# A change to a kernel

A Trainium2 kernel in raw Bass. Each change is traced through the code before it is run; then its result is given, and at the end why.

## The inputs

From the reference program:

~~~python
kernel_name = 'mk_recurrent_d1_jaxref_r4_ee35cf'
_drawn_inputs = setup_inputs
def setup_inputs(seed: int=0):
    np.random.seed(seed)
    _w = jnp.asarray
    def _L0_attn_setup():
        import jax, jax.numpy as jnp
        import numpy as np
        N_HEADS = 16
        ROPE_BASE = 10000.0
        def _rope(x):
            B, L, H, Dh = x.shape
            half = Dh // 2
            inv_freq = 1.0 / ROPE_BASE ** (jnp.arange(0, half, dtype=jnp.float32) / half)
            ang = jnp.arange(L, dtype=jnp.float32)[:, None] * inv_freq[None, :]
            cos = jnp.concatenate([jnp.cos(ang), jnp.cos(ang)], axis=-1).astype(x.dtype)
            sin = jnp.concatenate([jnp.sin(ang), jnp.sin(ang)], axis=-1).astype(x.dtype)
            cos = cos[None, :, None, :]
            sin = sin[None, :, None, :]
            x1, x2 = (x[..., :half], x[..., half:])
            rot = jnp.concatenate([-x2, x1], axis=-1)
            return x * cos + rot * sin
        key = jax.random.key(seed)
        k1, k2, k3 = jax.random.split(key, 3)
        B, L, D = (2, 512, 256)
        x = jax.random.normal(k1, (B, L, D), dtype=jnp.float32)
        w_qkv = jax.random.normal(k2, (3 * D, D), dtype=jnp.float32) * D ** (-0.5)
        w_out = jax.random.normal(k3, (D, D), dtype=jnp.float32) * D ** (-0.5)
        return {'x': x, 'w_qkv': w_qkv, 'w_out': w_out}
    _L0_attn_in = _L0_attn_setup()
    def _L0_ffn_setup():
        import jax, jax.numpy as jnp
        import numpy as np
        B, S, H, E, D = (4, 1024, 256, 8, 64)
        key = jax.random.key(seed)
        k0, k1, k2, k3, k4 = jax.random.split(key, 5)
        scale_h = 1.0 / np.sqrt(H)
        scale_d = 1.0 / np.sqrt(D)
        return {'x': jax.random.normal(k0, (B, S, H), dtype=jnp.float32), 'gate_w': jax.random.normal(k1, (E, H), dtype=jnp.float32) * scale_h, 'wg': jax.random.normal(k2, (E, H, D), dtype=jnp.float32) * scale_h, 'wu': jax.random.normal(k3, (E, H, D), dtype=jnp.float32) * scale_h, 'wd': jax.random.normal(k4, (E, D, H), dtype=jnp.float32) * scale_d}
    _L0_ffn_in = _L0_ffn_setup()
    _d = {'L0_attn_x': _L0_attn_in['x'], 'L0_attn_w_qkv': _L0_attn_in['w_qkv'], 'L0_attn_w_out': _L0_attn_in['w_out'], 'L0_ffn_gate_w': _L0_ffn_in['gate_w'], 'L0_ffn_wg': _L0_ffn_in['wg'], 'L0_ffn_wu': _L0_ffn_in['wu'], 'L0_ffn_wd': _L0_ffn_in['wd']}
    _x0 = _d['L0_attn_x']
    _d['L0_attn_x'] = jax.random.normal(jax.random.fold_in(jax.random.key(seed), 1), (2, 2048, 256), dtype=_x0.dtype)
    del _x0
    return _d
def setup_inputs(seed=0):
    import zlib
    import numpy as np
    out = dict(_drawn_inputs(seed))
    spreads = {}
    factors = {}
    for name, (base, spread) in spreads.items():
        noise = np.random.default_rng([zlib.crc32(name.encode()), seed]).standard_normal(out[name].shape)
        drawn = base * np.exp(spread * noise) if base else spread * noise
        out[name] = jnp.asarray(drawn.astype(out[name].dtype))
    for name, factor in factors.items():
        out[name] = (out[name] * factor).astype(out[name].dtype)
    return out
~~~

## The kernel

This version passes the check below. Parts that the changes do not touch are left out, as marked.

~~~python
import concourse.bass as bass
from concourse import mybir
from contextlib import ExitStack
def layer_kernel(nc, x_in, w_in, wout_in, wg_in, wu_in, wd_in, rope_in, ident_in, rank_in, out):
    F32, BF16, F32R = mybir.dt.float32, mybir.dt.bfloat16, mybir.dt.float32r
    ALU, ACT, AX = mybir.AluOpType, mybir.ActivationFunctionType, mybir.AxisListType
    B, L, D = 2, 2048, 256
    H, DH = 16, 16
    E, DE = 8, 64
    P = 128
    NT = B * L // P
    GT = 4
    NG = NT // GT
    W = GT * P
    KC = D // P
    KB = L // P
# ... lines 17 to 28 left out
    FB = 3
# ... lines 30 to 33 left out
    NPART = 2
    KR = 3 * DH
    KS = KR + NPART
    ABASE = 64
    HM = 2 * KC
    NM = NPART * HM
    NH = B * H
    QT = L // W
    SCALE = DH ** -0.5
    EPS = 1e-5
    NC = B * KC
    NR = 4
    CP = NH // 2 // NC
    LOADS = 6
    CUTS = 4
    NBB = 3
    PVB = 3
    AB = 4
# ... lines 52 to 55 left out
    with ctx:
        def sb(name, shape, dt=F32):
            return ctx.enter_context(nc.sbuf_tensor(name, shape, dt))
        def sem(name):
            return ctx.enter_context(nc.semaphore(name))
        parts_d = nc.dram_tensor("parts_d", (NPART, 2, B * D, L), F32, kind="Internal").ap()
        onum_d = nc.dram_tensor("onum_d", (B * D, L), F32, kind="Internal").ap()
        orec_d = nc.dram_tensor("orec_d", (NH, L), F32, kind="Internal").ap()
        xs_d = nc.dram_tensor("xs_d", (NF * P, D), F32, kind="Internal").ap()
        ys_d = nc.dram_tensor("ys_d", (NF * P, D), F32, kind="Internal").ap()
        x_sb = sb("x_sb", [P, NT, D])
        v_sb = sb("v_sb", [P, NT, D])
        gate = sb("gate", [P, NT, D])
        turn = sb("turn", [P, NT, 2 * DH])
        ident = sb("ident", [P, P])
# ... lines 71 to 76 stand in the diff
        table_in = sb("table_in", [P, 3])
        qs = [sb(f"qs{i}", [P, L]) for i in range(2)]
        ks = [sb(f"ks{i}", [P, L]) for i in range(2)]
        ARENA = 18800
        arena = sb("arena", [P, ARENA])
        at = [0]
        def cut(shape, dt=F32):
# ... lines 84 to 87 left out
            flat = arena[:, at[0]:at[0] + words]
            at[0] += words
            assert at[0] <= ARENA
# ... lines 91 to 96 left out
        w_sb = cut([KC, QK + VG])
        xnT = [cut([KC, W]) for _ in range(2)]
# ... lines 99 to 104 left out
        rope = cut([NT, 3 * DH // 2])
        GROUPS_END = at[0]
        at[0] = 0
        onum = cut([NC, L])
        orec = cut([L])
        HEADS_AT = at[0]
        assert HEADS_AT >= GROUPS_END
        at[0] = 0
        wgu = cut([KC, E, 2 * DE])
        wd2 = cut([E, D])
        xs = [cut([FG, D]) for _ in range(XR)]
        xsT = [cut([KC, P]) for _ in range(2)]
# ... lines 117 to 121 left out
        assert at[0] <= HEADS_AT
        at[0] = HEADS_AT
# ... lines 124 to 126 left out
        mrow = cut([NPART * KB])
        spread = [cut([L // P]) for _ in range(2)]
        wo_sb = cut([KC, D])
        res_at = at[0]
        prob = [cut([L]) for _ in range(2)]
        pst = [prob[i].rearrange("p (m t) -> p m t", m=NM) for i in range(2)]
        after_prob, at[0] = at[0], res_at
        res = [cut([2, D]) for _ in range(NR)]
        assert at[0] <= after_prob
        at[0] = after_prob
        vst = [cut([KB, 32]) for _ in range(2)]
        osb = [cut([W]) for _ in range(2)]
        zeros_at = at[0]
        zeros = cut([ZR, D])
        after_zeros, at[0] = at[0], zeros_at
# ... lines 142 to 148 left out
        assert at[0] <= after_zeros
        at[0] = after_zeros
# ... lines 151 to 161 left out
        ps = ctx.enter_context(nc.psum_tensor("ps", [P, 8, 512], F32))
        def bank_b(i):
            return ps[:, i, :].bitcast(BF16)
        x_loaded = [sem(f"x_loaded{i}") for i in range(len(XCUT) - 1)]
        first_loaded = sem("first_loaded")
# ... lines 167 to 209 left out
        first_ones = sem("first_ones")
# ... lines 211 to 213 left out
        a_loaded = [sem(f"a_loaded{i}") for i in range(2)]
        half_loaded = sem("half_loaded")
        e_scored = sem("e_scored")
        e_reduced = sem("e_reduced")
        a_scored = [sem(f"a_scored{i}") for i in range(2)]
        a_reduced = [sem(f"a_reduced{i}") for i in range(2)]
# ... lines 220 to 227 stand in the diff
        o_stored = [sem(f"o_stored{i}") for i in range(2)]
        spread_in = [sem(f"spread_in{i}") for i in range(2)]
        rec_ready = [sem(f"rec_ready{i}") for i in range(2)]
# ... lines 231 to 245 stand in the diff
        from_one = [*pv_done, *exp_done, *o_out, *o_stored, *a_reduced, *spread_in, *rec_stored]
# ... lines 247 to 257 stand in the diff
            for i, (q_part, k_part) in enumerate(((0, 0), (0, 1), (1, 0))):
                at = base + i * DH
                eng.dma_start(qstack[at:at + DH, cols], parts_d[q_part, 0, rows, cols]).then_inc(done, 16)
                eng.dma_start(kstack[at:at + DH, cols], parts_d[k_part, 1, rows, cols]).then_inc(done, 16)
        @block.sync
        def _(sp):
            for i, (lo, hi) in enumerate(zip(XCUT, XCUT[1:])):
                sp.dma_start(x_sb[:, lo:hi, :], x_v[:, lo:hi, :]).then_inc(x_loaded[i], 16)
# ... lines 266 to 270 left out
            for p in range(NT // 2):
                b, t = divmod(p, KB // 2)
                sp.wait_ge(pt_out, 2 * p + 2)
                for m in range(NPART * 2):
                    a, qk = divmod(m, 2)
                    sp.dma_start(parts_d[a, qk, b * D:(b + 1) * D, t * 2 * P:(t + 1) * 2 * P].rearrange(
                        "(c p) t -> p c t", p=P),
                        pst[p % 2][:, m * KC:(m + 1) * KC, :]).then_inc(parts_stored[p % 2], 16)
                for i in range(2 * p, min(2 * p + 2, NF // ZR)):
                    clear_rows(i)
# ... lines 281 to 287 stand in the diff
                    for i in range(2):
                        sp.wait_ge(parts_stored[i], PSTORES * NT // 8)
                    stack_loads(sp, 0, qs[0], ks[0], ABASE, a_loaded[0], slice(L // 2, L))
                    stack_loads(sp, 0, qs[0], ks[0], 0, loaded[0], slice(L // 2, L))
                if p == NT // 4 + 1:
                    stack_loads(sp, 1, qs[1], ks[1], ABASE, a_loaded[1])
                if p == NT // 4 + 2:
                    stack_loads(sp, 1, qs[1], ks[1], 0, loaded[1])
            def load_a(head, s):
                stack_loads(sp, head, qs[s], ks[s], ABASE, a_loaded[s])
            def load(head, s):
                stack_loads(sp, head, qs[s], ks[s], 0, loaded[s])
            def shift(head, s):
                sp.wait_ge(mrow_ready, head + 1)
# ... lines 302 to 307 stand in the diff
                sp.dma_start(spread[s], osb[s][0:P:32, :]).then_inc(spread_in[s], 16)
                for c in range(QT):
                    sp.dma_start(onum_d[bass.ds(head * DH, DH), c * W:(c + 1) * W],
                                 osb[s][32 * c + 1:32 * c + 1 + DH, :]).then_inc(o_stored[s], 16)
            def store_inverse(head, s, pi):
# ... lines 313 to 318 stand in the diff
                if m:
                    sp.wait_ge(chunk_weighed, m)
                for s in range(2):
                    sp.wait_ge(o_stored[s], past(16 * QT * (m * CP + p1)))
                sp.dma_start(onum[rows, m, :], onum_d[m * P + rows.start:m * P + rows.stop, :]).then_inc(chunk_loaded, 16)
                for s in range(2):
                    sp.wait_ge(rec_stored[s], past(16 * (m * CP + p1)))
                src = orec_d[heads, :].unsqueeze(1).to_broadcast([(p1 - p0) * 2, DH, L])
                sp.dma_start(orec[rows, :], src).then_inc(chunk_loaded, 16)
# ... lines 328 to 341 left out
            def load_experts():
                sp.wait_ge(won_ready, 1)
                for k in range(KC):
                    for i, src in enumerate((wg_in, wu_in)):
                        sp.dma_start(wgu[:, k, :, i * DE:(i + 1) * DE],
                                     src[:, k, :].rearrange("p (e f) -> p e f", f=DE)).then_inc(expert_weights, 16)
# ... lines 348 to 355 left out
            def pair(pi, between=None):
                for s in range(2):
                    n = pi * 2 + s
                    known = isinstance(n, int)
                    if not known or n + 1 < NH:
                        shift(n + 1, 1 - s)
                    if not known or n + 3 < NH:
                        sp.wait_ge(a_scored[1], n * KB + KB)
# ... lines 364 to 374 stand in the diff
            sp.wait_ge(rows_sorted, 16 * NT)
            for g in range(XR):
                load_sorted(g)
            pair(FB - 1, experts)
            for m in range(NC):
                peeled = 2 * (m == NC - 1)
                with sp.Fori(max(m * CP, FB), (m + 1) * CP - peeled) as pi:
                    pair(pi)
                if m == 0:
                    for i in range(XR):
                        sp.wait_ge(y_stored[i], 16 * len(range(i, NF // FG, XR)))
                if not peeled:
                    load_chunk(m, 0, CP)
# ... lines 388 to 394 stand in the diff
        @block.scalar
        def _(act):
            for dst, src in ((ident[:], ident_in), (w_sb, w_in)):
                act.dma_start(dst, src).then_inc(first_loaded, 16)
            for dst, src in ((rope, rope_in), (rank[:], rank_in)):
                act.dma_start(dst, src).then_inc(weights_loaded, 16)
            act.dma_start(wo_sb, wout_in).then_inc(wo_loaded, 16)
            def root(k):
                ts = slice(XCUT[k], XCUT[k + 1])
# ... lines 404 to 416 left out
            def xt_copy(n, i):
# ... lines 418 to 420 left out
                nc.scalar.copy(xnT[n % 2][:, :, i * 2 * P:(i + 1) * 2 * P],
                               ps[:, 4, :].rearrange("p (k t) -> p k t", k=KC)).then_inc(xt_out, 1)
            def qkv_copy(t):
# ... lines 424 to 427 left out
                nc.scalar.copy(qk_s[t % GT], ps[:, o, :])
                nc.scalar.copy(v_sb[:, t:t + 1, :], ps[:, o + 1, 0:D].unsqueeze(1))
                nc.scalar.copy(logits[:, t, :], ps[:, o + 1, D:VG]).then_inc(qkv_out, 1)
            def high_part(t):
# ... lines 432 to 435 left out
                nc.scalar.copy(pst[p % 2][:, 0:HM, half * P:(half + 1) * P].bitcast(F32R),
                               ps[:, 5, :].rearrange("p (m t) -> p m t", m=HM)).then_inc(hi_out, 1)
# ... lines 438 to 459 left out
            def sums_out(s, pi):
                act.wait_ge(pv_done[1], past(pi * KB + (s + 1) * NB2))
                act.wait_ge(spread_in[s], past(pi * 16))
                act.wait_ge(o_stored[s], past(pi * (16 * QT)))
                nc.scalar.copy(osb[s], ps[:, PVB, :]).then_inc(o_out[s], 1)
            def turned_out(i):
# ... lines 466 to 468 left out
                nc.scalar.copy(xsT[i % 2], ps[:, AB, 0:D].rearrange("p (k t) -> p k t", k=KC)).then_inc(xs_out, 1)
            def experts():
                sums_out(1, FB - 1)
                turned_out(0)
                for i in range(NF + 2):
                    if i + 1 < NF:
                        turned_out(i + 1)
                    if i < NF:
# ... lines 477 to 479 left out
                        nc.scalar.activation(hr[i % 2], ps[:, AB + 1 + i % 2, 0:DE], ACT.Relu).then_inc(relu_done, 1)
                    if i >= 2:
# ... lines 482 to 484 left out
                            act.wait_ge(y_stored[g % XR], g // XR * 16)
                        nc.scalar.activation(ysb[g % XR][:, z, :], ps[:, AB + 3, 0:D], ACT.Silu).then_inc(y_out, 1)
                act.wait_ge(xs_out, NF)
                nc.scalar.activation(xsT[0][:, 0, 0:1], xsT[0][:, 0, 0:1], ACT.Exp)
            def exps(pi, s, first):
# ... lines 490 to 496 stand in the diff
                        if isinstance(pi, int) and pi == 0 and s == 0 and kb == 0 and c == 2:
                            act.wait_ge(counts_done, 1)
                            nc.scalar.copy(counts, ps[:, PVB, 0:2 * E]).then_inc(counts_out, 1)
                        if kb == 0 and c == QT - 1 and not first:
                            sums_out(1 - s, pi - 1 + s)
            exps(0, 0, True)
            exps(0, 1, False)
            for pi in range(1, FB):
                for s in range(2):
                    exps(pi, s, False)
# ... lines 507 to 515 stand in the diff
                act.dma_start(out_v[:, 2 * n:2 * n + 2, :], res[n % NR]).then_inc(res_stored[n % NR], 16)
            for i in range(NR):
                act.wait_ge(res_stored[i], 16 * B * ENDT // NR)
        @block.vector
        def _(dve):
            base, count = [0], [0]
            def link(ins, wait=True):
                count[0] += 1
                ins.then_inc(dve_step, 1)
                if wait:
                    dve.wait_ge(dve_step, base[0] + count[0])
            def statistics(lo, hi):
                for t in range(lo, hi):
                    nc.vector.bn_stats(stats[:, t, :], x_sb[:, t, :]).then_inc(stats_done, 1)
            def moments(k):
                ts = slice(XCUT[k], XCUT[k + 1])
                dve.wait_ge(stats_done, ts.stop)
                link(nc.vector.tensor_tensor(mean[:, ts], stats[:, ts, 1], stats[:, ts, 4], ALU.add))
                link(nc.vector.tensor_scalar(mean[:, ts], mean[:, ts], 0.5, None, ALU.mult))
                link(nc.vector.tensor_tensor(tmp[:, 0, ts], stats[:, ts, 1], stats[:, ts, 4], ALU.subtract))
                link(nc.vector.tensor_tensor(tmp[:, 0, ts], tmp[:, 0, ts], tmp[:, 0, ts], ALU.mult))
                link(nc.vector.tensor_tensor(tmp[:, 1, ts], stats[:, ts, 2], stats[:, ts, 5], ALU.add))
                link(nc.vector.tensor_scalar(tmp[:, 1, ts], tmp[:, 1, ts], 1.0 / D, EPS, ALU.mult, ALU.add))
                nc.vector.scalar_tensor_tensor(out=tmp[:, 2, ts], in0=tmp[:, 0, ts], scalar=0.25, in1=tmp[:, 1, ts],
                                               op0=ALU.mult, op1=ALU.add).then_inc(var_ready, 1)
            def inverse(k):
                ts = slice(XCUT[k], XCUT[k + 1])
                dve.wait_ge(std_ready, k + 1)
                link(nc.vector.reciprocal(rstd[:, ts], tmp[:, 3, ts]))
                nc.vector.scalar_tensor_tensor(out=shift_x[:, ts], in0=mean[:, ts], scalar=-1.0, in1=rstd[:, ts],
                                               op0=ALU.mult, op1=ALU.mult).then_inc(norm_ready, 1)
            dve.wait_ge(counters_set, 1)
            nc.vector.memset(table_in[:, 0:1], 0.0).then_inc(table_set, 1)
            for k in range(2):
# ... lines 550 to 553 left out
                if k == 0:
                    for j in range(GT):
                        ins = nc.vector.tensor_scalar(gate[:, j, :], x_sb[:, j, :], mean[:, j:j + 1], rstd[:, j:j + 1],
                                                      ALU.subtract, ALU.mult)
# ... lines 558 to 565 left out
            def rotate(t):
                heads = QK // DH
# ... lines 568 to 570 left out
                full = [P, heads, 2, DH]
                nc.vector.tensor_tensor(rab[t % 2].rearrange("p (h w d) -> p h w d", w=2, d=DH),
                                        qk_s[t % GT].rearrange("p (h o d) -> p h o d", o=1, d=DH).to_broadcast(full),
                                        turn[:, t:t + 1, :].rearrange("p o (w d) -> p o w d", w=2).to_broadcast(full),
                                        ALU.mult).then_inc(rotated, 1)
            def low_part(t):
                dve.wait_ge(hi_out, t + 1)
                p, half = divmod(t, 2)
                here = slice(half * P, (half + 1) * P)
                nc.vector.tensor_tensor(pst[p % 2][:, HM:NM, here].bitcast(F32R),
                                        ps[:, 5, :].rearrange("p (m t) -> p m t", m=HM),
                                        pst[p % 2][:, 0:HM, here], ALU.subtract).then_inc(pt_out, 1)
            def reduce_early(n, t, u):
                dve.wait_ge(e_scored, n + 1)
                nc.vector.tensor_reduce(most[0][:, t, u:u + 1], ps[:, 6:8, :], AX.XY, ALU.max).then_inc(e_reduced, 1)
# ... lines 586 to 609 left out
            def reduce(t, head_slot, tile, u):
                dve.wait_ge(a_scored[u], t + (1 - KB))
                nc.vector.tensor_reduce(most[head_slot][:, tile, u:u + 1], ps[:, AB + 2 * u:AB + 2 + 2 * u, :], AX.XY,
                                        ALU.max).then_inc(a_reduced[u], 1)
            def cut_maxima(k, head, head_slot, slot_before=None, uses=None):
                if k == 0:
                    if isinstance(head, int) and head == 0:
                        dve.wait_ge(e_reduced, NU)
                    else:
                        for u in range(2):
                            dve.wait_ge(a_reduced[u], past(head * KB))
                    link(nc.vector.tensor_reduce(best_m, most[head_slot], AX.X, ALU.max), wait=False)
                else:
                    dve.wait_ge(dve_step, base[0] + count[0])
                if k == 1:
                    link(nc.vector.tensor_copy(mpart[:, 0:KB].bitcast(F32R), best_m), wait=False)
# ... lines 626 to 628 left out
                elif k == 3:
                    if uses is not None:
                        dve.wait_ge(shift_loaded[slot_before], uses)
                    nc.vector.transpose(mrow, mpart).then_inc(mrow_ready, 1)
# ... lines 633 to 637 left out
            def choose():
# ... lines 639 to 644 left out
                nc.vector.tensor_tensor(won, hit, best_l.unsqueeze(2).to_broadcast(full), ALU.is_equal).then_inc(won_ready, 1)
# ... lines 646 to 662 left out
            def experts_of_tiles(k):
                end = ends[(E.bit_length() - 1) % 2][:, E:2 * E - 1]
                by_8 = expert_f.rearrange("p (g z) -> p g z", z=FP)
                if k == 0:
                    route(nc.vector.tensor_tensor(past_end, tile_no.unsqueeze(2).to_broadcast([P, NE, E - 1]),
                                                  end.unsqueeze(1).to_broadcast([P, NE, E - 1]), ALU.is_ge))
                elif k == 1:
                    route(nc.vector.tensor_reduce(expert_f, past_end, AX.X, ALU.add))
                elif k == 2:
                    route(nc.vector.tensor_tensor(by_8, by_8, places.unsqueeze(1).to_broadcast([P, NE // FP, FP]), ALU.mult))
# ... lines 673 to 676 left out
            base[0], count[0] = SETUP_STEPS, 0
# ... lines 678 to 684 left out
            assert count[0] == CUTS - 1
            def invert(s, n):
                dve.wait_ge(spread_in[s], past(n * 16))
                nc.vector.reciprocal(spread[s], spread[s]).then_inc(rec_ready[s], 1)
            def step(pi, last_pair, s, kb):
                g = pi * (2 * KB) + (s * KB + kb)
                ahead = kb + AHEAD - KB
                coming = not (last_pair and s == 1)
                if kb == 1 and s == 0 and isinstance(pi, int) and pi == 0:
                    assign()
                elif kb == 1 and isinstance(pi, int) and pi < FB:
                    experts_of_tiles(pi * 2 + s - 1)
                if kb == 4:
                    invert(1 - s, pi + s)
# ... lines 699 to 704 left out
            def pair(pi, last_pair):
                for s in range(2):
                    for kb in range(KB):
                        step(pi, last_pair, s, kb)
            def experts():
                for i in range(NF + 1):
                    if i < NF:
                        dve.wait_ge(relu_done, i + 1)
                        nc.vector.tensor_tensor(hu[i % 2], hr[i % 2], ps[:, AB + 1 + i % 2, DE:2 * DE], ALU.mult).then_inc(hu_ready, 1)
# ... lines 714 to 718 left out
                        nc.vector.tensor_tensor(inter[i % 2][:, 0:DE], hu[i % 2], hr[i % 2],
                                                ALU.mult).then_inc(inter_ready, 1)
                    if i >= 1:
# ... lines 722 to 724 left out
                        nc.vector.tensor_copy(interT[(i - 1) % 2], ps[:, PVB, 0:P]).then_inc(inter_out, 1)
            for pi in range(FB):
                base[0], count[0] = pi * (2 * (CUTS - 1)) + (SETUP_STEPS + CUTS - 1), 0
                pair(pi, False)
                assert count[0] == 2 * (CUTS - 1)
            experts()
            with dve.Fori(FB, NP - 1) as pi:
                base[0], count[0] = pi * (2 * (CUTS - 1)) + (SETUP_STEPS + CUTS - 1), 0
                pair(pi, False)
# ... lines 734 to 749 stand in the diff
                    if n >= NR:
                        dve.wait_ge(res_stored[n % NR], 16 * (n // NR))
                    link(nc.vector.tensor_tensor(res[n % NR], ps[:, n % 4, :].rearrange("p (t d) -> p t d", d=D),
                                                 gate[:, 2 * n:2 * n + 2, :], ALU.mult))
                    nc.vector.tensor_tensor(res[n % NR], res[n % NR], x_sb[:, 2 * n:2 * n + 2, :],
                                            ALU.add).then_inc(res_ready[n % NR], 1)
        @block.gpsimd
        def _(pool):
# ... lines 758 to 771 left out
            for z in range(FP):
                nc.gpsimd.memset(places[:, z:z + 1], float(E ** z))
            for i in range(2):
                nc.gpsimd.memset(held[i][:, 0:KB, :], 0.0)
            for s in range(2):
                ins = nc.gpsimd.memset(vst[s], 1.0)
# ... lines 778 to 785 stand in the diff
                nc.gpsimd.tensor_copy(turn[:, :, lo:lo + hd], rope[:, :, src:src + hd]).then_inc(turn_ready, 1)
            def add_turned(t):
                pool.wait_ge(rotated, t + 1)
                if t >= 2:
                    pool.wait_ge(pt_done, t - 1)
                turned = rab[t % 2].rearrange("p (h w a d) -> p h w a d", w=2, a=2, d=DH // 2)
                out = rq[t % 2].rearrange("p (h a d) -> p h a d", a=2, d=DH // 2)
                for a in range(2):
                    TT(out[:, :, a, :], turned[:, :, 0, a, :], turned[:, :, 1, 1 - a, :], ALU.add).then_inc(rope_done, 1)
# ... lines 795 to 809 left out
            def place(so_far):
                pool.wait_ge(off_ready, 1)
                full = [P, NT, E]
                step(TT(hit, so_far[:, KB:, :], off.unsqueeze(1).to_broadcast(full), ALU.add))
                step(TT(hit, hit, won, ALU.mult))
                for n in (4, 2):
                    step(TT(hit[:, :, 0:n], hit[:, :, 0:n], hit[:, :, n:2 * n], ALU.add))
                step(TT(pos_f.unsqueeze(2), hit[:, :, 0:1], hit[:, :, 1:2], ALU.add))
# ... lines 818 to 820 left out
            def scatter(lo, hi):
                for t in range(lo, hi):
# ... lines 823 to 826 left out
            def collect(lo, hi):
                if lo == 0:
# ... lines 829 to 831 left out
                for t in range(lo, hi):
# ... lines 833 to 836 left out
            def stage(b, j, s, pi):
                pool.wait_ge(o_out[s], past(pi))
                h = j * 2 + s
                pool.wait_ge(consts_ready, 1)
                nc.gpsimd.tensor_copy(vst[s][:, :, 1:1 + DH],
                                      v_sb[:, b * KB:(b + 1) * KB, bass.ds(h * DH, DH)]).then_inc(v_staged[s], 1)
            def weigh(m):
                pool.wait_ge(chunk_loaded, 16 * 2 * (m + 1))
                nc.gpsimd.tensor_tensor(onum[:, m, :], onum[:, m, :], orec, ALU.mult).then_inc(chunk_weighed, 1)
# ... lines 846 to 863 left out
            for pi in range(2, FB):
                for s in range(2):
                    stage(0, pi, s, pi)
            for s in range(2):
                stage(0, FB, s, FB)
            collect(0, SC)
            stage(0, FB + 1, 0, FB + 1)
            collect(SC, 2 * SC)
            stage(0, FB + 1, 1, FB + 1)
            collect(2 * SC, NT)
            for m in range(1, NC):
                b, first = divmod(m * CP, H // 2)
                skip = max(0, FB + 2 - m * CP)
                with pool.Fori(first + skip, first + CP) as j:
# ... lines 878 to 883 stand in the diff
            pe.wait_ge(first_loaded, 16 * 2)
            def turn_x(n, i):
                pe.wait_ge(xn_ready, n + 1)
                if n or i:
                    pe.wait_ge(xt_out, n * 2 + i)
                for j in range(2 * i, 2 * i + 2):
                    for k in range(KC):
                        last = nc.tensor.transpose(ps[:, 4, (2 * k + j % 2) * P:(2 * k + j % 2 + 1) * P],
                                                   gate[:, n * GT + j, k * P:(k + 1) * P], ident[:])
                last.then_inc(xt_done, 1)
            def qkv(t):
# ... lines 895 to 900 left out
                for k in range(KC):
                    xt = xnT[n % 2][:, k, j * P:(j + 1) * P]
                    nc.tensor.matmul(ps[:, o, :], xt, w_sb[:, k, 0:QK], start=(k == 0), stop=(k == KC - 1))
                    last = nc.tensor.matmul(ps[:, o + 1, 0:VG], xt, w_sb[:, k, QK:QK + VG],
                                            start=(k == 0), stop=(k == KC - 1))
                last.then_inc(qkv_done, 1)
            def turn_q(t):
# ... lines 908 to 910 left out
                for q in range(HM):
                    last = nc.tensor.transpose(ps[:, 5, q * P:(q + 1) * P], rq[t % 2][:, q * P:(q + 1) * P], ident[:])
                last.then_inc(pt_done, 1)
            def score_early(n, t, u):
# ... lines 915 to 921 left out
                for h, base in enumerate((ABASE, 0)):
                    last = nc.tensor.matmul(ps[:, 6 + h, :], qs[0][base:base + KR, t * P:(t + 1) * P].bitcast(F32R),
                                            ks[0][base:base + KR, (2 * u + h) * W:(2 * u + h + 1) * W].bitcast(F32R),
# ... lines 925 to 947 left out
            def score_a(t, head_slot, tile, c):
                u, half = divmod(c, 2)
                if half == 0:
                    pe.wait_ge(a_reduced[u], past(t - KB))
                ins = nc.tensor.matmul(ps[:, AB + c, :], qs[head_slot][ABASE:ABASE + KR, tile * P:(tile + 1) * P].bitcast(F32R),
                                       ks[head_slot][ABASE:ABASE + KR, c * W:(c + 1) * W].bitcast(F32R), start=True, stop=True)
# ... lines 954 to 970 stand in the diff
                                            prob[kb % 2][:, c * W + lo:c * W + hi],
                                            start=(kb == 0 and half == 0), stop=(kb == KB - 1 and half == 1))
                if half:
                    last.then_inc(pv_done[kb % 2], 1)
            pe.wait_ge(pt_out, NT)
# ... lines 976 to 978 left out
            for t in range(KB, AHEAD):
                if t == AHEAD - 1:
                    pe.wait_ge(loaded[0], 16 * LOADS)
                    pe.wait_ge(shift_loaded[0], 64)
                    for c in range(QT - 1):
                        score(0, 0, 0, c)
                for c in range(QT):
                    score_a(t, t // KB, t % KB, c)
            pe.wait_ge(own_ready, 1)
            nc.tensor.matmul(ps[:, PVB, 0:E], before_b[:], own_b, start=True, stop=True)
            nc.tensor.matmul(ps[:, PVB, E:2 * E], ones_b[:], own_b, start=True, stop=True).then_inc(counts_done, 1)
            pe.wait_ge(counts_out, 1)
            score(0, 0, 0, QT - 1)
            def pair(pi, last_pair, hold=False):
                for s in range(2):
                    for kb in range(KB):
                        held_back = hold and s == 1 and kb == KB - 1
                        g = pi * (2 * KB) + (s * KB + kb)
                        ahead = kb + AHEAD - KB
                        with_a = not last_pair or (s == 0 and ahead < KB)
                        with_b = not (last_pair and s == 1 and kb == KB - 1)
                        a_slot = (s + 1 + ahead // KB) % 2
                        b_slot, b_pi = (s, pi) if kb < KB - 1 else (1 - s, pi + s)
                        if with_a and ahead % KB == 0:
# ... lines 1003 to 1009 stand in the diff
                            if with_a:
                                score_a(g + AHEAD, a_slot, ahead % KB, c)
                            if c % 2:
                                weigh_values(pi, s, kb, c // 2)
            def turn_sorted(i):
# ... lines 1015 to 1019 left out
                for k in range(KC):
                    last = nc.tensor.transpose(ps[:, AB, k * P:(k + 1) * P], xs[g % XR][:, z, k * P:(k + 1) * P], ident[:])
                last.then_inc(xs_turned, 1)
            def experts():
# ... lines 1024 to 1026 left out
                for u in range(2):
                    pe.wait_ge(a_reduced[u], past(FB * 2 * KB + AHEAD - KB))
                pe.wait_ge(o_out[1], past(FB))
# ... lines 1030 to 1036 left out
                for i in range(NF + 2):
                    if i + 1 < NF:
                        turn_sorted(i + 1)
                    if i < NF:
# ... lines 1041 to 1045 left out
                        for k in range(KC):
                            last = nc.tensor.matmul(ps[:, AB + 1 + i % 2, 0:2 * DE], xsT[i % 2][:, k, :],
                                                    wgu[:, k, bass.ds(which[i], 1), :], start=(k == 0), stop=(k == KC - 1))
                        last.then_inc(hid_done, 1)
                    if 1 <= i <= NF:
# ... lines 1051 to 1053 left out
                        nc.tensor.transpose(ps[:, PVB, 0:P], inter[(i - 1) % 2], ident[:]).then_inc(inter_turned, 1)
                    if i >= 2:
# ... lines 1056 to 1058 left out
                        nc.tensor.matmul(ps[:, AB + 3, 0:D], interT[(i - 2) % 2], wd2[:, bass.ds(which.pop(i - 2), 1), :],
# ... lines 1060 to 1063 left out
            for pi in range(FB):
                pair(pi, False, hold=(pi == FB - 1))
            experts()
            score(FB, 0, 0, QT - 1)
            for pi in range(FB, NP - 1):
                pair(pi, False)
            pair(NP - 1, True)
            for b in range(B):
                for i in range(ENDT):
                    n = b * ENDT + i
# ... lines 1074 to 1083 stand in the diff
                        pe.wait_ge(res_ready[n % 4], n // 4)
                    for t in range(2):
                        for k in range(KC):
                            last = nc.tensor.matmul(ps[:, i % 4, t * D:(t + 1) * D],
                                                    onum[:, b * KC + k, (2 * i + t) * P:(2 * i + t + 1) * P], wo_sb[:, k, :],
                                                    start=(k == 0), stop=(k == KC - 1))
                    last.then_inc(proj_done, 1)
def kernel(L0_attn_x, L0_attn_w_qkv, L0_attn_w_out, L0_ffn_gate_w, L0_ffn_wg, L0_ffn_wu, L0_ffn_wd):
# ... lines 1092 to 1095 left out
    def rows(a):
# ... lines 1097 to 1103 left out
    arrays = {
        "x": x,
        "w": rows(np.concatenate([np.asarray(L0_attn_w_qkv), np.asarray(L0_ffn_gate_w)], axis=0).T),
        "wout": rows(np.asarray(L0_attn_w_out).T),
        "wg": rows(np.asarray(L0_ffn_wg).transpose(1, 0, 2).reshape(d, e * f)),
        "wu": rows(np.asarray(L0_ffn_wu).transpose(1, 0, 2).reshape(d, e * f)),
        "wd": rows(np.asarray(L0_ffn_wd).reshape(e * f, d)),
        "rope": np.tile(rows(table), (1, x.shape[0], 1)),
        "ident": np.eye(128, dtype=np.float32),
# ... lines 1113 to 1116 left out
    for name, a in arrays.items():
        feed[f"in_{name}"] = a
        args.append(nc.dram_tensor(f"in_{name}", a.shape, mybir.dt.from_np(a.dtype), kind="ExternalInput").ap())
    args.append(nc.dram_tensor("out", x.shape, mybir.dt.float32, kind="ExternalOutput").ap())
# ... lines 1121 to 1123 left out
~~~

## The check

Each version is built for the chip and then run in the instruction-level simulator with its race detector on. The run must end, and the outputs must be finite and agree with the reference within bounds. A version can fail by a data race, a semaphore race, a deadlock, NaN or inf, wrong values, a read of memory that it has not written, or a refusal by the build. The simulator fills memory that was never written with NaN and refuses most reads of bytes that still belong to an earlier tile. The race detector takes semaphore waits and drains, with what follows from them, as order. Queue order serves between TensorE's matmuls and transposes, except in the row-tile case below; on another engine it does not order a compute instruction's write after an earlier compute instruction's read, whatever the distance. It also counts as data races, when nothing orders them, two engines on one PSUM bank and 32-partition quadrant, reads included; two matmuls from different row tiles of one tiling mode into one bank and quadrant; and two Pool instructions in which different Q7 cores both read or both write the same 16 partitions, the cores being counted from each operand's start partition. A wait on an engine's compute instruction covers its earlier compute instructions. Most reads of SBUF or PSUM bytes last written under another tensor's name are refused, padding included.

## Change 1, to the kernel above

~~~diff
--- before.py
+++ after.py
@@ -71,6 +71,7 @@
         before_b = sb("before_b", [P, P], BF16)
         ones_b = sb("ones_b", [P, P], BF16)
         rank = sb("rank", [P, E])
+        sum_rows = sb("sum_rows", [P, P])
         mean = sb("mean", [P, NT])
         rstd = sb("rstd", [P, NT])
         shift_x = sb("shift_x", [P, NT])
@@ -220,8 +221,8 @@
         mrow_ready = sem("mrow_ready")
         shift_loaded = [sem(f"shift_loaded{i}") for i in range(2)]
         loaded = [sem(f"loaded{i}") for i in range(2)]
-        scored = [sem(f"scored{i}") for i in range(NBB)]
-        exp_done = [sem(f"exp_done{i}") for i in range(NBB)]
+        scored = [sem(f"scored{i}") for i in range(8)]
+        exp_done = [sem(f"exp_done{i}") for i in range(8)]
         pv_done = [sem(f"pv_done{i}") for i in range(2)]
         v_staged = [sem(f"v_staged{i}") for i in range(2)]
         o_out = [sem(f"o_out{i}") for i in range(2)]
@@ -231,15 +232,25 @@
         rec_stored = [sem(f"rec_stored{i}") for i in range(2)]
         chunk_loaded = sem("chunk_loaded")
         chunk_weighed = sem("chunk_weighed")
-        normed = sem("normed")
+        last_weighed = sem("last_weighed")
+        last_stored = sem("last_stored")
+        sums_spread = sem("sums_spread")
+        sum_rows_ready = sem("sum_rows_ready")
         proj_done = sem("proj_done")
         res_ready = [sem(f"res_ready{i}") for i in range(NR)]
         res_stored = [sem(f"res_stored{i}") for i in range(NR)]
         PSTORES = 16 * NPART * 2
         NW = 2
         NP = NH // 2
-        BUSES = [[len(range((i - s) % NBB, KB * QT, NBB)) for i in range(NBB)] for s in range(2)]
-        PAIR_BUSES = [BUSES[0][i] + BUSES[1][i] for i in range(NBB)]
+        BENDS = (28,)
+        def banks_of_pair():
+            oldest_first, banks = list(range(NBB)), []
+            for n in range(2 * KB * QT):
+                banks.append(oldest_first.pop(1 if n in BENDS else 0))
+                oldest_first.append(banks[-1])
+            return banks
+        BANKS = banks_of_pair()
+        PAIR_BUSES = [BANKS.count(i) for i in range(NBB)]
         NB2 = KB // 2
         ENDT = KB // 2
         SETUP_STEPS = 7 * (len(XCUT) - 1)
@@ -247,11 +258,20 @@
         counters_set = sem("counters_set")
         def past(n):
             return n + 1
-        def b_bank(s, kb, c):
-            return (kb * QT + c + s) % NBB
+        def place_in_pair(s, kb, c):
+            return (s * KB + kb) * QT + c
+        LAST_BANKS = [(4, 5, 6, 7, 0, 1, 2)[n % 7] for n in range(KB * QT)]
+        def last_head(pi, s):
+            return isinstance(pi, int) and pi == NP - 1 and s == 1
+        def b_bank(pi, s, kb, c):
+            return LAST_BANKS[kb * QT + c] if last_head(pi, s) else BANKS[place_in_pair(s, kb, c)]
         def b_before(pi, s, kb, c):
-            bank = b_bank(s, kb, c)
-            return pi * PAIR_BUSES[bank] + (s * BUSES[0][bank] + (kb * QT + c) // NBB)
+            bank = b_bank(pi, s, kb, c)
+            if last_head(pi, s):
+                pairs, now = (NP - 1) * BANKS.count(bank), BANKS[:KB * QT] + LAST_BANKS[:kb * QT + c]
+            else:
+                pairs, now = pi * PAIR_BUSES[bank], BANKS[:place_in_pair(s, kb, c)]
+            return pairs + now.count(bank)
         block = ctx.enter_context(nc.Block())
         def stack_loads(eng, head, qstack, kstack, base, done, cols=slice(0, L)):
             rows = bass.ds(head * DH, DH)
@@ -281,7 +301,7 @@
                 if p == NT // 8 - 1:
                     for i in range(2):
                         sp.wait_ge(parts_stored[i], PSTORES * NT // 16)
-                    sp.wait_ge(first_ones, 2)
+                    sp.wait_ge(first_ones, 4)
                     for base in (ABASE, 0):
                         stack_loads(sp, 0, qs[0], ks[0], base, half_loaded, slice(0, L // 2))
                 if p == NT // 4 - 1:
@@ -302,6 +322,9 @@
                 for q in range(4):
                     sp.dma_start(qs[s][KR:KS, :].rearrange("a (t q i) -> a t q i", q=4, i=32)[:, :, q, :],
                                  mrow[32 * q:32 * (q + 1), :]).then_inc(shift_loaded[s], 16)
+                    if isinstance(head, int) and head == NH - 1:
+                        sp.dma_start(qs[s][ABASE + KR:ABASE + KS, :].rearrange("a (t q i) -> a t q i", q=4, i=32)[:, :, q, :],
+                                     mrow[32 * q:32 * (q + 1), :]).then_inc(shift_loaded[s], 16)
             def store_sums(head, s, pi):
                 sp.wait_ge(o_out[s], past(pi + 1))
                 sp.wait_ge(rec_stored[s], past(pi * 16))
@@ -313,6 +336,18 @@
                 sp.wait_ge(rec_ready[s], pi + 1 + s)
                 sp.dma_start(orec_d[bass.ds(head, 1), :].rearrange("h (c t) -> (h c) t", t=L // P),
                              spread[s]).then_inc(rec_stored[s], 16)
+            def store_last():
+                sp.wait_ge(last_weighed, 1)
+                for c in range(QT):
+                    sp.dma_start(onum[P - DH:P, NC - 1, c * W:(c + 1) * W],
+                                 osb[1][32 * c + 1:32 * c + 1 + DH, :]).then_inc(last_stored, 16)
+            def load_head(head, s):
+                rows, m = slice(P - 2 * DH, P - DH), NC - 1
+                sp.wait_ge(o_stored[s], past(16 * QT * NP))
+                sp.dma_start(onum[rows, m, :], onum_d[head * DH:(head + 1) * DH, :]).then_inc(chunk_loaded, 16)
+                sp.wait_ge(rec_stored[s], past(16 * NP))
+                src = orec_d[head:head + 1, :].unsqueeze(1).to_broadcast([1, DH, L])
+                sp.dma_start(orec[rows, :], src).then_inc(chunk_loaded, 16)
             def load_chunk(m, p0, p1):
                 rows = slice(p0 * 2 * DH, p1 * 2 * DH)
                 heads = slice((m * CP + p0) * 2, (m * CP + p1) * 2)
@@ -364,11 +399,16 @@
                         load_a(n + 3, 1 - s)
                     if between and s:
                         between()
+                    if known and n == NH - 1:
+                        store_last()
+                        continue
                     store_sums(n, s, pi)
                     if not known or n + 2 < NH:
-                        sp.wait_ge(scored[b_bank(s, KB - 1, QT - 1)], b_before(pi, s, KB - 1, QT - 1) + 1)
+                        sp.wait_ge(scored[b_bank(pi, s, KB - 1, QT - 1)], b_before(pi, s, KB - 1, QT - 1) + 1)
                         load(n + 2, s)
                     store_inverse(n, s, pi)
+                    if known and n == NH - 2:
+                        load_head(n, s)
             for pi in range(FB - 1):
                 pair(pi)
             load_experts()
@@ -388,7 +428,6 @@
             pair(NP - 2)
             load_chunk(NC - 1, 0, CP - 1)
             pair(NP - 1)
-            load_chunk(NC - 1, CP - 1, CP)
             for n in range(1, B * ENDT, 2):
                 sp.wait_ge(res_ready[n % NR], n // NR + 1)
                 sp.dma_start(out_v[:, 2 * n:2 * n + 2, :], res[n % NR]).then_inc(res_stored[n % NR], 16)
@@ -490,7 +529,7 @@
                 for kb in range(KB):
                     act.wait_ge(pv_done[kb % 2], past(pi * KB + (s * NB2 + kb // 2)))
                     for c in range(QT):
-                        bank = b_bank(s, kb, c)
+                        bank = b_bank(pi, s, kb, c)
                         act.wait_ge(scored[bank], b_before(pi, s, kb, c) + 1)
                         nc.scalar.activation(prob[kb % 2][:, c * W:(c + 1) * W], ps[:, bank, :], ACT.Exp,
                                              scale=SCALE).then_inc(exp_done[bank], 1)
@@ -507,9 +546,11 @@
             experts()
             exps(FB, 0, True)
             exps(FB, 1, False)
-            with act.Fori(FB + 1, NP) as pi:
+            with act.Fori(FB + 1, NP - 1) as pi:
                 for s in range(2):
                     exps(pi, s, False)
+            for s in range(2):
+                exps(NP - 1, s, False)
             sums_out(1, NP - 1)
             for n in range(0, B * ENDT, 2):
                 act.wait_ge(res_ready[n % NR], n // NR + 1)
@@ -734,16 +775,14 @@
                 assert count[0] == 2 * (CUTS - 1)
             base[0], count[0] = (NP - 1) * (2 * (CUTS - 1)) + (SETUP_STEPS + CUTS - 1), 0
             pair(NP - 1, True)
-            invert(1, NP)
             base[0], count[0] = base[0] + count[0], 0
+            dve.wait_ge(sums_spread, 1)
+            link(nc.vector.reciprocal(prob[1][:, 0:W], ps[:, AB, :]))
+            dve.wait_ge(o_out[1], past(NP))
+            nc.vector.tensor_tensor(osb[1], osb[1], prob[1][:, 0:W], ALU.mult).then_inc(last_weighed, 1)
             for b in range(B):
                 for i in range(ENDT):
                     n = b * ENDT + i
-                    if n == ENDT // 2:
-                        dve.wait_ge(chunk_loaded, 16 * 2 * (NC + 1))
-                        for t in range(QT):
-                            sl = onum[:, NC - 1, t * W:(t + 1) * W]
-                            nc.vector.tensor_tensor(sl, sl, orec[:, t * W:(t + 1) * W], ALU.mult).then_inc(normed, 1)
                     if n == 0:
                         dve.wait_ge(gate_ready, 16 * NT)
                     dve.wait_ge(proj_done, n + 1)
@@ -778,8 +817,11 @@
             ins.then_inc(consts_ready, 1)
             pool.wait_ge(consts_ready, 1)
             for i in range(2):
-                nc.gpsimd.memset(ks[i][32:64, :], -1.0).then_inc(first_ones, 1)
-            pool.wait_ge(first_ones, 2)
+                for lo in (32, ABASE + 32):
+                    nc.gpsimd.memset(ks[i][lo:lo + 32, :], -1.0).then_inc(first_ones, 1)
+            pool.wait_ge(first_ones, 4)
+            nc.gpsimd.tensor_copy(sum_rows[:].rearrange("p (c i) -> p c i", i=32),
+                                  ident[:, 0:P:32].unsqueeze(2).to_broadcast([P, QT, 32])).then_inc(sum_rows_ready, 1)
             pool.wait_ge(weights_loaded, 16 * NW)
             hd = DH // 2
             for lo, src in ((0, 0), (hd, 0), (2 * hd, hd), (3 * hd, 2 * hd)):
@@ -878,6 +920,9 @@
                     for s in range(2):
                         stage(b, j, s, j + b * (H // 2))
                 weigh(m - 1)
+            pool.wait_ge(chunk_loaded, 16 * 2 * (NC + 1))
+            nc.gpsimd.tensor_tensor(onum[0:P - DH, NC - 1, :], onum[0:P - DH, NC - 1, :], orec[0:P - DH, :],
+                                    ALU.mult).then_inc(chunk_weighed, 1)
         @block.tensor
         def _(pe):
             pe.wait_ge(counters_set, 1)
@@ -954,17 +999,20 @@
                 if half:
                     ins.then_inc(a_scored[u], 1)
             def score(pi, s, kb, c):
-                bank = b_bank(s, kb, c)
+                bank = b_bank(pi, s, kb, c)
                 pe.wait_ge(exp_done[bank], past(b_before(pi, s, kb, c)))
-                nc.tensor.matmul(ps[:, bank, :], ks[s][0:KS, kb * P:(kb + 1) * P].bitcast(F32R),
-                                 qs[s][0:KS, c * W:(c + 1) * W].bitcast(F32R), start=True, stop=True).then_inc(scored[bank], 1)
+                if last_head(pi, s) and kb * QT + c < QT:
+                    pe.wait_ge(a_reduced[c // 2], past(NH * KB - KB))
+                at = ABASE if last_head(pi, s) and c % 2 else 0
+                nc.tensor.matmul(ps[:, bank, :], ks[s][at:at + KS, kb * P:(kb + 1) * P].bitcast(F32R),
+                                 qs[s][at:at + KS, c * W:(c + 1) * W].bitcast(F32R), start=True, stop=True).then_inc(scored[bank], 1)
             def weigh_values(pi, s, kb, half):
                 if kb == 0 and half == 0:
                     pe.wait_ge(v_staged[s], pi + 1)
                     pe.wait_ge(o_out[1 - s], past(pi + s))
                 if half == 0:
                     for c in range(1, QT):
-                        pe.wait_ge(exp_done[b_bank(s, kb, c)], past(b_before(pi, s, kb, c) + 1))
+                        pe.wait_ge(exp_done[b_bank(pi, s, kb, c)], past(b_before(pi, s, kb, c) + 1))
                 lo, hi = half * W // 2, (half + 1) * W // 2
                 for c in range(QT):
                     last = nc.tensor.matmul(ps[32 * c:32 * (c + 1), PVB, lo:hi], vst[s][:, kb, :],
@@ -1003,7 +1051,7 @@
                             pe.wait_ge(a_loaded[a_slot], (pi + 2) * (16 * LOADS))
                         if with_b and kb == KB - 1:
                             pe.wait_ge(loaded[b_slot], (pi + 1 + s) * (16 * LOADS))
-                            pe.wait_ge(shift_loaded[b_slot], (pi + 1 + s) * 64)
+                            pe.wait_ge(shift_loaded[b_slot], (pi + 1 + s) * 64 + 64 * last_head(b_pi, b_slot))
                         for c in range(QT):
                             if with_b and not (held_back and c == QT - 1):
                                 score(b_pi, b_slot, (kb + 1) % KB, c)
@@ -1074,10 +1122,14 @@
                     if n == 0:
                         pe.wait_ge(wo_loaded, 16)
                     if i == 0:
-                        pe.wait_ge(chunk_weighed, min(KC * (b + 1), NC - 1))
-                        pe.wait_ge(a_reduced[0], past(NH * KB - KB))
-                    if b == B - 1:
-                        pe.wait_ge(normed, i // 2 + 1)
+                        pe.wait_ge(chunk_weighed, KC * (b + 1))
+                    if b == B - 1 and i == 0:
+                        pe.wait_ge(last_stored, 16 * QT)
+                    if n == 1:
+                        pe.wait_ge(o_out[1], past(NP))
+                        pe.wait_ge(sum_rows_ready, 1)
+                        pe.wait_ge(exp_done[AB], past(LAST_BANKS.count(AB)))
+                        nc.tensor.matmul(ps[:, AB, :], sum_rows[:], osb[1], start=True, stop=True).then_inc(sums_spread, 1)
                     if n == PVB:
                         pe.wait_ge(o_out[1], past(NP))
                     if n >= 4:
~~~

### Trace

1. Hunks in order.
- `sum_rows` [P,P] F32 is added to SBUF.
- `scored` and `exp_done` grow to 8 semaphores each.
- `normed` goes. `last_weighed`, `last_stored`, `sums_spread` and `sum_rows_ready` come.
- `BANKS` (bend at 28), `LAST_BANKS`, `b_bank` and `b_before` are rewritten.
- The `first_ones` wait becomes 4.
- `shift` also writes `qs[1]` rows 112:114 for head 31.
- `store_last` and `load_head` are new. The pair tail changes and the final `load_chunk` goes.
- `exps` takes the new banks, and its last pair is peeled.
- DVE's last inversion and `normed` products go. A reciprocal of bank AB and a product on `osb[1]` come.
- Pool writes `ks` rows 96:128, builds `sum_rows`, and weighs chunk 3 on 112 partitions.
- PE alternates row bases for the last head, and a spreading matmul is added at n=1.

2. Space. Bytes per partition: `x_sb`, `v_sb` and `gate` take 98304, `turn` 4096, `ident` 512, the two BF16 squares 512, `rank` 32, `sum_rows` 512, three [P,32] tensors 384, `table_in` 12 (32 padded), `qs`/`ks` 32768, the arena 75200. The total is 212352 against about 212,800. The printed tensors fit with about 450 bytes left. An allocation in lines 151 to 161 cannot be seen.

3. Bank sequence. Uses 0..27 are n%3. At 28 the list is [1,2,0], so `pop(1)` gives 2, last used at 26. Then 29 gives 1 (last 25), 30 gives 0 (last 27), and the cycle 2,1,0 goes on. Use 125 is 1, 126 is 0, 127 is 2. The next pair opens 0,1,2, waiting on exps 126, 125 and 127. Those belong to kb=15, whose exps need `pv_done` of kb=13 and their own scores, all already issued on PE. No circle forms. `b_before` counts real earlier uses, so the thresholds match. The held score (FB,0,0,3) sits on bank 0 behind exp 0 of pair FB, and it is issued after `experts()` on PE.

4. Last head. Do A scores or old readers meet banks 4..7? For c=0..3, `pe.wait_ge(a_reduced[c // 2], past(NH * KB - KB))` asks 497, which is the initial 1 plus 496 reduces. Its first score is issued at s=0, kb=15, where `ahead` is AHEAD-1 >= 16, so no `score_a` remains. n=4 goes to bank 0, previously place 63 (35%3=2, bank 0), covered by its exp count. n=7 returns to bank 4 from row tile 64 after n=0 from row tile 0. Two row tiles on one bank need real order, and the `exp_done[4]` wait for the first use gives it. n=63 lies on bank 4.

5. Are the operands at base 64 complete? `stack_loads` fills rows 64..111 with the same three parts as base 0. Head 31's A load happens at n=28 and nothing overwrites it. `ks` rows 112,113 hold -1.0 from `memset(ks[i][lo:lo + 32, :], -1.0)` with lo=96. The loads over 96..111 come behind `sp.wait_ge(first_ones, 4)`. `qs[1]` rows 112,113 get four extra DMAs. The PE wait is 16*64+64 = 1088, and the slot's increments make 1088.

6. Tail counts. `chunk_loaded` is 4*32 plus 32 from `load_head`, 160, which Pool asks as 16*2*5. `load_head` writes rows 96..111 for head 30, 30-24=6, so the offset 96 is right. `orec` is free because `load_chunk(3,...)` waited `chunk_weighed` 3. `chunk_weighed` reaches 4, and PE asks 2 then 4. `last_stored` reaches 64. Pool's product covers partitions 0..111 and the SP DMA writes 112..127, disjoint.

7. Spreading matmul. `sum_rows[p, 32c+i]` = `ident[p, 32c]`, so each output row in block c is `osb[1][32c]`, the sum, as `vst` column 0 is 1.0. PE waits `o_out[1]` at 17, `sum_rows_ready`, and `exp_done[AB]` at 11, with ten uses of bank 4. DVE waits `sums_spread` before writing `prob[1]`, whose PV readers finished before `o_out[1]`. `res` takes 2048 words, exactly `prob[0]`, so `prob[1]` is untouched by it. DVE reads one PSUM input. PE projects into 0..3 meanwhile, and n=0 needs nothing from DVE, so no circle arises. The final `weigh_values` waits cover exps 61, 62 and 63, and ACT completion covers 60, which frees banks 0, 1 and 2.

8. Pool neighbours. Memsets at start partitions 32 and 96 write different partitions, and `pool.wait_ge(first_ones, 4)` separates them from the copy starting at 0.

9. Who writes the copy's input? It reads `ident[:, 0:P:32]`. The writer is `act.dma_start(dst, src).then_inc(first_loaded, 16)`. Pool's printed waits ahead of the copy are `consts_ready` and `first_ones`, both raised by Pool's own memsets. The next wait, `pool.wait_ge(weights_loaded, 16 * NW)`, stands after the copy and counts only `rope` and `rank`. The Trainium skill's "DMA: Bandwidth & Descriptors" says that DMAs of one queue are not ordered and that the completion semaphore shows landing. The only printed compute wait on `first_loaded` is PE's `pe.wait_ge(first_loaded, 16 * 2)`, and nothing printed leads from PE back to Pool here. Lines 758 to 771 are left out and could hold a wait. On the printed lines the DMA write and the Pool read are unordered.

10. How would it show? Four 2048-wide memsets precede the copy, so in time the small `ident` DMA has very likely landed. NaN or a never-written read is then unlikely, and the detector would report a missing order between the DMA's write and Pool's read. PE's `sum_rows_ready` wait protects only the copy's output.

11. Weighing. Bank sequence, thresholds, row-tile alternation, tail counts and values close. Space closes on the printed tensors. The one open place is Pool's new read of `ident` with no visible wait on `first_loaded`, present on every schedule and met early. The forecast is a data race on `ident`, with the left-out Pool preamble as the remaining doubt.

Verdict before the run: it fails with a data race (chance of passing: 36 in 100).

### Result

The version failed with a data race.

~~~text
RaceCondition: Single-core race (core 0)
READ(ident) without proper synchronization with prior op WRITE(ident) that updates first_loaded to 16, but this READ only waited on first_loaded >= 0. The prior op is SDMA packets on HWDGE queue of Activation (qActDynamicHW) engines 0,1,2,3,4,5,6,7,8,9,10,11,12,13,14,15 (#0 on engine 0).
Prior Instruction I-1197 : ACT DMACopy out=[dt.float32@ident_set:[[128, 128], [1, 128]]] in=[dt.float32@in_ident_set:[[128, 128], [1, 128]]] queue=qActDynamicHW mode=Copy oob_is_err=True cce_op=AluOpType.bypass single_packet=False ant_dge_precooked=True  update:S[first_loaded]+=16
Current Instruction I-5504 :  PL TensorCopy wait:S[first_ones]>=4 out=[dt.float32@sum_rows_set:[[128, 128], [1, 128]]] in=[dt.float32@ident_set:[[128, 128], [32, 4], [0, 32]]]  update:S[sum_rows_ready]++1
~~~

## Trying a fix

Step 9 found it: the message's READ(ident) is Pool's TensorCopy into `sum_rows`, which waits only on `first_ones` at 4, while ACT's DMACopy raises `first_loaded` by 16. The `w_in` load raises it too, so only the full 32 proves that `ident` landed; Pool must wait for that before the copy.

~~~diff
--- before.py
+++ after.py
@@ -821,4 +821,5 @@
                     nc.gpsimd.memset(ks[i][lo:lo + 32, :], -1.0).then_inc(first_ones, 1)
             pool.wait_ge(first_ones, 4)
+            pool.wait_ge(first_loaded, 16 * 2)
             nc.gpsimd.tensor_copy(sum_rows[:].rearrange("p (c i) -> p c i", i=32),
                                   ident[:, 0:P:32].unsqueeze(2).to_broadcast([P, QT, 32])).then_inc(sum_rows_ready, 1)
~~~

`first_loaded` receives 16 from each of two ACT DMAs, so 32 orders the `ident` write before Pool's copy, and PE already waits for the same count. The ACT loads are issued first on their queue and need nothing from Pool in the printed lines, so no circle is expected. The risk is a second fault that this race hid, in the row tiles of the last head or in the tail's reuse of `osb[1]` and `prob[1]`. Chance of passing: 72 in 100.

The patched version passed the check.

The run confirms that Pool's wait for 32 on `first_loaded` orders the copy behind the `ident` load, and the check meets no second fault behind this one; the patched version was not run on a chip. The patch cures the fault and keeps the whole change. The wait also covers the `w_in` load and stands ahead of the `turn` copies, so the copy into `sum_rows` and the `turn` copies are all held until that load has landed. If the wait and the copy into `sum_rows` both stood after the `turn` copies, this wait would not hold those.

## Why change 1 failed

The deciding rule is that of the counts of a DMA's completion semaphore only the full one shows that its data has landed, which the Trainium skill's page "DMA: Bandwidth & Descriptors" states; here Pool's waits ahead of the copy, on its own instructions, prove nothing of the `ident` load. Two loads share `first_loaded`, so the full count here is the total of both.

Before the change, no printed Pool instruction read `ident`; PE's transposes read it behind PE's own wait on that semaphore.

On a chip. By the skill's rule a chip is exposed too. If the DMA were late, `sum_rows` would hold stale data and the last head's sums would be spread wrongly. Four long memsets make that unlikely in time, but nothing forbids it (not run).

The trace in hindsight. The forecast was right. Step 9 decided it: it asked who writes `ident`, listed Pool's waits and found none on `first_loaded`. Recounted and confirmed: 212352 bytes with about 450 to spare, uses 125, 126, 127 on banks 1, 0, 2, 497 for `a_reduced`, 1088 for `shift_loaded`, 160 for `chunk_loaded`, ten uses of bank 4. Step 2 could not see the allocations in lines 151 to 161, and step 9 rested on the unseen Pool preamble. The failing run settles both: the version built, and no wait on `first_loaded` stood there. The patched version keeps the other changes and passed, so the doubts closed in steps 3 to 8 are settled as far as the simulator goes.

To carry over. When a change adds a reader of a DMA-loaded constant on an engine that has not read it before, look on that engine, ahead of the read, for a wait that covers the full count of that load's own semaphore, summed over all the loads that share it, or for a wait on an instruction of another engine that itself stands behind such a wait. A wait on the engine's own memsets does not prove it landed.
